# A change to a kernel

A Trainium2 kernel in raw Bass. Each change is traced through the code before it is run; then its result is given, and at the end why.

## The inputs

From the reference program:

~~~python
kernel_name = 'mk_gnn_preln_d4_gnn_r64_111ab1'
~~~

The reference program's inputs, by name, type and shape:

~~~text
x: float32 [100000, 64]
src: int32 [50000]
dst: int32 [50000]
edge_type_16: int32 [50000]
L0_gnn_weight: float32 [16, 64, 64]
L1_gnn_Wl: float32 [3, 64, 64]
L1_gnn_Wr: float32 [3, 64, 64]
L1_gnn_b: float32 [3, 64]
L2_gnn_weight1: float32 [64, 64]
L2_gnn_weight2: float32 [64, 64]
L3_gnn_Wl1: float32 [128, 64]
L3_gnn_bl1: float32 [128]
L3_gnn_Wr1: float32 [128, 64]
L3_gnn_br1: float32 [128]
L3_gnn_att1: float32 [4, 32]
L3_gnn_bias1: float32 [128]
L3_gnn_Wl2: float32 [64, 128]
L3_gnn_bl2: float32 [64]
L3_gnn_Wr2: float32 [64, 128]
L3_gnn_br2: float32 [64]
L3_gnn_att2: float32 [1, 64]
L3_gnn_bias2: float32 [64]
~~~

## The kernel

This version passes the check below. Parts that the changes do not touch are left out, as marked.

~~~python
from contextlib import ExitStack
import numpy as np
import concourse.bass as bass
from concourse import mybir
ALU = mybir.AluOpType
ACT = mybir.ActivationFunctionType
F32 = mybir.dt.float32
F16 = mybir.dt.float16
I32 = mybir.dt.int32
AX_X = mybir.AxisListType.X
P = 128
N = 100000
E = 50000
D = 64
D2 = 2 * D
C = 28
CHUNKS = 14
TURNS = CHUNKS // 2
TILES = C * CHUNKS
# ... lines 20 to 26 left out
NC = 16
NCHUNKS = NT // NC
# ... lines 29 to 48 left out
        self.eng, self.sem, self.n = eng, sem, 0
# ... lines 50 to 58 left out
def build_program(nc, x, src, dst, etype, w0, wl, wr, wb, w1, w2, gwl1, gbl1, gwr1, gbr1, gatt1, gbias1,
                  gwl2, gbl2, gwr2, gbr2, gatt2, gbias2, out):
    with ExitStack() as ctx:
# ... lines 62 to 86 left out
        same, tail, rest = edges("same"), edges("tail"), edges("rest")
# ... lines 88 to 95 left out
        G = sb("G", [P, 2, C * D])
        XB = sb("XB", [P, 2, C * D])
        HH = sb("HH", [P, 2, C * D2])
        R = sb("R", [P, 2, C * D2])
        O = sb("O", [P, 2, C * D2])
        PG = sb("PG", [P, 2, PC * D])
        AT = sb("AT", [P, 2, 512])
        SX = sb("SX", [P, 2, 1024])
        XC = sb("XC", [P, C * D])
        SQ = sb("SQ", [P, C * D])
        IW = sb("IW", [P, 2, C], I32)
        st = sb("st", [P, 4, C])
        fw = sb("fw", [P, 2, 6, HCOLS])
        info = XC[:, 0:LOB * HI * 2].rearrange("p (l h c) -> p l h c", l=LOB, c=2)
# ... lines 110 to 136 left out
        VB = sb("VB", [P, D])
        PS = ctx.enter_context(nc.psum_tensor("PS", [P, 8, 512], F32))
        def sem(name):
            return ctx.enter_context(nc.semaphore(name))
# ... lines 141 to 147 left out
        s_xn = [sem(f"node_rows_loaded{j}") for j in range(7)]
        s_nh, s_nunit, s_nput, s_nadd = sem("node_h_halves"), sem("node_units_made"), sem("node_units_put"), sem("node_rows_added")
        s_nout = [sem(f"node_rows_stored{j}") for j in range(3)]
        s_hot2, s_counted, s_deg = sem("source_one_hots_made"), sem("sources_counted"), sem("out_degree_step")
        s_asked, s_moved = sem("sort_asked_of_pool"), sem("sort_rows_moved")
        s_move, s_place = sem("sort_dma_done"), [sem("records_placed0"), sem("records_placed1")]
        BITS = PAD.bit_length()
        SETUP_ASKS, PASS_ASKS = 3, 2
        g_flat, x_flat = (t.rearrange("p b n -> p (b n)") for t in (G[:], XB[:]))
        record = g_flat[:, 0:4 * TILES].bitcast(I32)
        fields_of = record.rearrange("p (t k) -> p k t", k=4)
        one, zeros, place, as_int = (g_flat[:, (4 + k) * TILES:(5 + k) * TILES] for k in range(4))
        number = x_flat[:, 0:TILES]
        all_sums, before_me, masked = (x_flat[:, TILES + k * P:TILES + (k + 1) * P] for k in range(3))
        few = x_flat[:, TILES + 3 * P:TILES + 3 * P + 8]
        w_record = x_flat[:, TILES + 4 * P:TILES + 4 * P + 4 * C].bitcast(I32)
        w_place = x_flat[:, TILES + 5 * P:TILES + 5 * P + C].bitcast(I32)
        places = place.bitcast(I32)
        s_cols = sem("partition_columns_made")
        s_trans = sem("setup_products_made")
        s_hot, s_binned, s_bins, s_info = sem("one_hots_made"), sem("one_hots_used"), sem("bins_made"), sem("node_info_stored")
        s_pg, s_pst, s_infog = [sem("x_rows_gathered0"), sem("x_rows_gathered1")], [sem("x_rows_stored0"), sem("x_rows_stored1")], sem("info_gathered")
        s_infoc = sem("info_copied")
        s_xc, s_sq, s_var, s_std = sem("ln_centred"), sem("ln_squared"), sem("ln_variance"), sem("ln_deviation")
        s_ld, s_st = [sem("loaded0"), sem("loaded1")], [sem("stored0"), sem("stored1")]
        s_res = [sem("residual_loaded0"), sem("residual_loaded1")]
        s_turned, s_copied = sem("groups_transposed"), sem("transposed_copied")
        s_mult, s_out = sem("groups_multiplied"), sem("products_copied")
        s_ready, s_done = sem("chunk_ready"), sem("chunk_done")
        s_carry = sem("carry_multiplied")
        s_g = [sem("gathered0"), sem("gathered1")]
        s_scan = sem("chunk_scanned")
        s_patch, s_patched = sem("patch_rows_gathered"), sem("patch_rows_scattered")
        s_prep, s_lone = sem("prep_step"), sem("lone_xl2_stored")
        s_exp, s_elu = sem("exponentials_made"), sem("elu_made")
# ... lines 183 to 189 stand in the diff
        SM_STEPS = 17
        s_sc = [sem("output_rows_scattered0"), sem("output_rows_scattered1")]
        s_x, s_xd = [sem(f"x_of_src_loaded{k}") for k in range(3)], sem("x_of_dst_loaded")
        s_h, s_turn, s_at = sem("h_halves_made"), sem("rows_and_types_turned"), sem("turned_rows_copied")
        s_mask, s_mhalf, s_mcopy = sem("mask_halves_made"), sem("message_halves_multiplied"), sem("messages_copied")
        s_unit, s_put = sem("edge_units_made"), sem("edge_units_put")
        s_vars, s_devs, s_scales = sem("edge_variances"), sem("edge_deviations"), sem("edge_scales")
        s_escan, s_chain, s_added = sem("messages_summed"), sem("chain_added"), sem("x_of_dst_added")
        s_norm0, s_lnorm3 = sem("table0_halves_made"), sem("lone3_halves_made")
        s_kept = {name: [sem(f"{name}_stored0"), sem(f"{name}_stored1")] for name in ("lone0", "lone1", "lone2", "lone3", "table0")}
        s_kept_res = sem("resid0_stored")
        s_ecarry, s_first = sem("first_carries_made"), sem("first_tail_rows_gathered")
        s_fnorm, s_fput = sem("first_tail_rows_made"), sem("first_tail_rows_scattered")
        CD = C * D
        ALL = GROUPS * CHUNKS
        def edge_units(v):
            made = [("step0", v), ("back2", v - 3)], [("step1", v - 1), ("sum", v - 1), ("back1", v - 2)], [("step2", v - 2), ("back0", v - 1)]
            return [[(stage, u) for stage, u in part if 0 <= u < ALL] for part in made]
        EDGE_UNITS = [unit for v in range(ALL + 3) for part in edge_units(v) for unit in part]
        UNIT_AT = {unit: n for n, unit in enumerate(EDGE_UNITS)}
        EDGE_RING = 3
        MSG = [O[:, k, CD:CD + 256] for k in range(2)]
        LONE = [[O[:, k, CD + 256 * (n + 1):CD + 256 * (n + 2)] for k in range(2)] for n in range(3)]
        STATS = O[:, 0, CD + 1024:CD + 1024 + 6 * C].rearrange("p (c k) -> p c k", k=6)
        LN_AT = CD + 1024 + 6 * C
        DIFF, DIFF2 = (O[:, 0, LN_AT + k * C:LN_AT + (k + 1) * C] for k in range(2))
        LNS = [[O[:, 0, LN_AT + (2 + 5 * kind + k) * C:LN_AT + (3 + 5 * kind + k) * C] for k in range(5)] for kind in range(3)]
        LAST = [O[:, 1, CD + 1024 + k * D:CD + 1024 + (k + 1) * D] for k in range(2)]
        XS = [XB[:, 0, :], XB[:, 1, :], SQ[:]]
        XD = XC[:]
        ident16, types16 = zeroh[:, 512 - P:], tmp[:].bitcast(F16)[:, 0:TILES]
        INFO = EE[:, 0:2, :].rearrange("p k t -> p (k t)").rearrange("p (t c) -> p t c", c=2)
        def quarters(t, h):
            return t.rearrange("p (a h n) -> p h a n", a=2, h=2)[:, h]
        NORMS = [("h", 0)]
        for i in range(CHUNKS + 2):
            NORMS += [("table0", i - 2)] * (0 <= i - 2 < CHUNKS) + [("h", i + 1)] * (i + 1 < CHUNKS) + [("lone3", i - 1)] * (0 <= i - 1 < CHUNKS)
        NORM_AT = {norm: n for n, norm in enumerate(NORMS)}
        KIND = {"h": 0, "table0": 1, "lone3": 2}
        flat = [t.rearrange("p b n -> p (b n)") for t in (R[:], O[:], PG[:], fw[:].rearrange("p b f k -> p b (f k)"))]
        NW = NC * D
        XN = [flat[0][0:NP_, j * NW:(j + 1) * NW] for j in range(7)]
        HN = [flat[1][0:NP_, j * NW:(j + 1) * NW] for j in range(2)]
        RN = [flat[1][0:NP_, (2 + j) * NW:(3 + j) * NW] for j in range(3)]
        NTURNED = [AT[:, k, 0:4 * NP_] for k in range(2)]
        NLONE = [[SX[:, k, 0:4 * NP_] for k in range(2)], [SX[:, k, 512:512 + 4 * NP_] for k in range(2)],
                 [flat[2][:, k * 512:k * 512 + 4 * NP_] for k in range(2)]]
        NSTATS = flat[1][0:NP_, 5 * NW:5 * NW + 6 * NC].rearrange("p (c k) -> p c k", k=6)
        NLN = [flat[1][0:NP_, 5 * NW + (6 + k) * NC:5 * NW + (7 + k) * NC] for k in range(6)]
# ... lines 239 to 244 stand in the diff
        BANKS = 8
        HOT_COLS = 7
        HOT_BATCHES = TILES // HOT_COLS // 4
        HOT_P = [SX[:].bitcast(F16)[:, b, 0:HOT_COLS * P].rearrange("p (j n) -> p j n", n=P) for b in range(2)]
        HOT_T = [XB[:].bitcast(F16)[:, b, 0:HOT_COLS * TILES].rearrange("p (j n) -> p j n", n=TILES) for b in range(2)]
        HOT_AT = [flat[3][:, b * 2 * HOT_COLS:(b + 1) * 2 * HOT_COLS].rearrange("p (f j) -> p f j", f=2) for b in range(2)]
        SRC_P, SRC_T = EE[:, 8, :], EE[:, 9, :]
        MASKED = [SX[:].rearrange("p b n -> p (b n)"), EE[:, 6:, :].rearrange("p k t -> p (k t)")[:, 0:2048]]
        counts, before = {}, {}
        def plan(phase, **adds):
            for name, n in adds.items():
                before[phase, name] = counts.get(name, 0)
                counts[name] = counts.get(name, 0) + n
        plan("prep", patch=16, carry=1, ln=1)
        LAYERS = [f"layer{k}" for k in range(4)]
        for k, layer in enumerate(LAYERS):
            normed = k >= 2
            plan(layer, ld=TURNS * 16, res=normed * TURNS * 16, st=(1 + normed) * TURNS * 16, tot=TURNS * 16, gath=TURNS * 16 * C,
                 scan=CHUNKS, ready=CHUNKS + 1, group=GROUPS * CHUNKS + 1, done=(CHUNKS + 1) * normed, ln=normed * (CHUNKS + 1), carry=1,
                 patch=(2 + normed) * 16, patched=(1 + normed) * 16)
        plan("att1", ld=TURNS * 16, st=TURNS * 16, gath=TURNS * 16 * C, ready=CHUNKS, group=GROUPS * CHUNKS, patch=16)
        plan("sum1", ld=TURNS * 16, st=TURNS * 16, scan=CHUNKS, ready=CHUNKS + 1, group=GROUPS * CHUNKS + 1, carry=1,
             patch=16, patched=32)
        plan("att2", ld=TURNS * 16, st=TURNS * 16, gath=TURNS * 16 * C, done=CHUNKS, patch=16)
        plan("sum2", ld=2 * TURNS * 16, st=TURNS * 16, scan=CHUNKS, ready=CHUNKS, carry=1, patch=32, patched=16)
        BAR = {name: n for n, name in enumerate(["setup", "bins", "edges", "prep"])}
        for name in LAYERS:
            BAR[name] = len(BAR)
            BAR[name + " patch"] = len(BAR)
        for name in ("att1", "soft1", "sum1", "sum1 patch", "att2", "soft2", "sum2", "sum2 patch"):
            BAR[name] = len(BAR)
        AHEAD = 2
        XL = [t.rearrange("p b n -> p (b n)") for t in (G[:], XB[:])]
        def chunk(t, c, width):
            return t[:, bass.ds(c * width, width)]
        def over(ap, n):
            return ap.unsqueeze(2).broadcast_to([ap.shape[0], ap.shape[1], n])
        def cut(ap, n=D):
            return ap.rearrange("p (m n) -> p m n", n=n)
# ... lines 284 to 298 left out
        def _(sp):
            barrier = Barrier(sp)
            FULL = P - 1
            REST = E - FULL * TILES
            sp.wait_ge(s_fill, 6)
            for to, of in ((dsti, dst), (srci, src), (tmp[:].bitcast(I32), etype)):
                sp.dma_start(to[0:FULL, :], of[0:FULL * TILES].rearrange("(p t) -> p t", t=TILES)).then_inc(s_in, 16)
                sp.dma_start(to[FULL:P, 0:REST], of[FULL * TILES:E].rearrange("(p t) -> p t", p=1)).then_inc(s_in, 16)
# ... lines 307 to 310 left out
            loads += [(SQ[:, 0:D], gwl1), (SQ[:, D:D2], gwr1), (SQ[0:D, D2:2 * D2], gwl2), (SQ[D:P, D2:2 * D2], gwr2)]
            loads += [(BS[:], wb[0:2].unsqueeze(0))]
            loads += [(BG2[:, 0:D], gbl2.unsqueeze(0)), (BG2[:, D:], gbr2.unsqueeze(0))]
            loads += [(attb2[:], gatt2.rearrange("h c -> (h c)").partition_broadcast(P)),
                      (bias2b[:], gbias2.partition_broadcast(P)), (bias1c[:], gbias1.unsqueeze(1)),
                      (lastb[:], wb[2].partition_broadcast(P)), (bl1b[:], gbl1.partition_broadcast(P)), (blc[:, 0:1], gbl1.unsqueeze(1)), (blc[:, 1:2], gbr1.unsqueeze(1))]
            loads += [(ATTD[h * (D2 // HEADS):(h + 1) * (D2 // HEADS), h:h + 1], gatt1[h].unsqueeze(1)) for h in range(HEADS)]
            loads += [(bsc[r * D:(r + 1) * D, k:k + 1], wb[k].unsqueeze(1)) for r in range(2) for k in range(3)]
            loads += [(bsc[r * D:(r + 1) * D, 3:4], gbias2.unsqueeze(1)) for r in range(2)]
# ... lines 320 to 350 left out
            keep("lone0", lone[0], 0, G[:, 0, :])
            for i in range(CHUNKS + 2):
# ... lines 353 to 356 left out
                if 0 <= chained < CHUNKS:
                    sp.wait_ge(s_put, UNIT_AT["back0", GROUPS * chained + GROUPS - 1] + 1)
                    keep("lone1", lone[1], chained, HH[:, chained % 2, 0:CD])
                    sp.wait_ge(s_put, UNIT_AT["back1", GROUPS * chained + GROUPS - 1] + 1)
                    keep("lone2", lone[2], chained, HH[:, chained % 2, CD:])
# ... lines 362 to 368 left out
                if now < CHUNKS:
                    sp.wait_ge(s_h, 2 * now + 2)
                    keep("lone0", lone[0], now, G[:, now % 2, :])
# ... lines 372 to 383 left out
            sp.dma_start(states_l2[ROWS:ROWS + 1, :], XC[0:1, 0:D]).then_inc(s_lone, 16)
# ... lines 385 to 387 left out
            def layer_streams(phase, late, stores, finished, c_of=lambda i: i):
# ... lines 389 to 391 left out
                def store(i, it, b):
# ... lines 393 to 395 left out
                    sp.wait_ge(s_st[b], before[phase, "st"] + 16 * len(stores(0, 0)) * (it + 1))
# ... lines 397 to 414 left out
            def layer_program(k, layer):
                normed = k >= 2
                kept = 1 + normed
                def right_in(i, b):
                    sp.dma_start(cut(HH[:, b, :], D2)[:, :, D:], cut(chunk(table[k], i, CD))).then_inc(s_ld[b], 16)
                def residual_in(i, b):
                    sp.dma_start(XB[:, b, :], chunk(resid[k - 2], i, CD)).then_inc(s_res[b], 16)
                def states_out(i, b):
                    sp.dma_start(chunk(table[k + 1], i, CD), O[:, b, 0:CD]).then_inc(s_st[b], 16)
                    if normed:
                        sp.dma_start(chunk(resid[k - 1], i, CD), XB[:, b, :]).then_inc(s_st[b], 16)
                def stored(b, turns):
                    sp.wait_ge(s_st[b], before[layer, "st"] + 16 * kept * turns)
# ... lines 428 to 464 left out
            def att1_states(i, b):
                sp.dma_start(XB[:, b, :], chunk(table[4], i * (-1) + (CHUNKS - 1), CD)).then_inc(s_ld[b], 16)
# ... lines 467 to 475 left out
            for b in range(2):
                att1_turn(CHUNKS - 2 + b, None, b, more=False)
                sp.wait_ge(s_st[b], before["att1", "st"] + 16 * TURNS)
# ... lines 479 to 482 left out
            def sums(i, it, b, more=True):
                sp.wait_ge(s_scan, before["sum1", "scan"] + 1 + i)
                sp.dma_start(chunk(total_g1, i, 2 * CD), R[:, b, :]).then_inc(s_st[b], 16)
                sp.wait_ge(s_st[b], before["sum1", "st"] + 16 * (it + 1))
# ... lines 487 to 501 left out
            def load_nodes(k):
                sp.dma_start(XN[k % 7], chunk(x_nodes, k, NW)).then_inc(s_xn[k % 7], 16)
            def node_slot(j):
                if 0 <= j - NLAG < NCHUNKS:
                    sp.wait_ge(s_nadd, j - NLAG + 1)
                    sp.dma_start(chunk(out_nodes, j - NLAG, NW), RN[(j - NLAG) % 3]).then_inc(s_nout[(j - NLAG) % 3], 16)
                    if j - NLAG + 7 < NCHUNKS:
                        load_nodes(j - NLAG + 7)
            def dst_rows(i, b):
                sp.dma_start(XB[:, b, :], chunk(table_r2, CHUNKS - 1 - i, CD)).then_inc(s_ld[b], 16)
# ... lines 512 to 515 left out
            for i in range(CHUNKS):
                for j in range(4):
                    node_slot(4 * i + j)
                sp.wait_ge(s_done, before["att2", "done"] + 1 + i)
                sp.dma_start(chunk(xl2, CHUNKS - 1 - i, CD), G[:, i % 2, :]).then_inc(s_st[i % 2], 16)
                if i + 2 < CHUNKS:
                    dst_rows(i + 2, i % 2)
            for b in range(2):
                sp.wait_ge(s_st[b], before["att2", "st"] + 16 * TURNS)
# ... lines 525 to 531 left out
            layer_streams(
                "sum2", lambda c, b: [(G[:, b, :], chunk(xl2, c, CD)), (XB[:, b, :], chunk(resid[2], c, CD))],
# ... lines 534 to 538 left out
        def _(pool):
# ... lines 540 to 552 left out
            pool.iota(XC[:, 0:HI + 1].bitcast(I32), pattern=[[1, HI + 1]], base=0, channel_multiplier=0).then_inc(s_const, 1)
# ... lines 554 to 575 left out
            with pool.If(disorder > 0):
# ... lines 577 to 580 left out
                pool.nop().then_inc(s_moved, 1)
# ... lines 582 to 640 left out
            def gathers(phase, table_, idx, free):
                for i in range(CHUNKS):
# ... lines 643 to 646 left out
                    for j in range(C):
                        gather(G[:, b, j * D:(j + 1) * D], table_, idx[:, at + j:at + j + 1], table_.shape[0] - 1, s_g[b])
# ... lines 649 to 654 left out
            gather(XB[:, 0, 0:D], by_row(resid[0]), at_tail, ROWS - 1, s_first)
            pool.wait_ge(s_fnorm, 1)
            scatter(O[:, 0, 0:D], states[0], to_tail, ROWS - 1, s_fput)
            scatter(XB[:, 0, 0:D], by_row(resid[0]), to_tail, ROWS - 1, s_fput)
            pool.wait_ge(s_fput, 32)
            for k, layer in enumerate(LAYERS):
# ... lines 661 to 665 left out
                gather(HH[:, 0, D:D2], states[k][0:2 * ROWS, :], at_tail, ROWS - 1, s_patch)
                if normed:
                    gather(XB[:, 0, 0:D], by_row(resid[k - 2]), at_tail, ROWS - 1, s_patch)
# ... lines 669 to 675 left out
                if normed:
                    scatter(XB[:, 0, 0:D], by_row(resid[k - 1]), to_tail, ROWS - 1, s_patched)
            after("att1")
            gather(VB[:], states[3], last_tail4, 3 * ROWS - 1, s_patch)
# ... lines 680 to 686 left out
            gather(VB[:], by_row(table_r2), last_tail, ROWS - 1, s_patch)
            gathers("att2", states_l2, dsti, lambda i, it, b: pool.wait_ge(s_st[b], before["att2", "st"] + 16 * it))
# ... lines 689 to 696 left out
            gather(XB[:, 0, 0:D], by_row(resid[2]), at_tail, ROWS - 1, s_patch)
# ... lines 698 to 701 left out
        def _(dve):
# ... lines 703 to 712 left out
            step(dve.memset(HH[:], 0.0))
            step(dve.memset(R[:], 0.0))
            dve.wait_ge(s_const, 5)
            step(cast(iota_h[:], XC[:, 0:HI + 1].bitcast(I32)))
            step(cast(relc[:], XC[:, 0:RELS // 2].bitcast(I32)))
# ... lines 718 to 729 left out
            step(tt(one[:, 1:], number[:, 0:TILES - 1], number[:, 1:], ALU.is_gt))
            step(tt(one[:, 0:1], few[:, 1:2], number[:, 0:1], ALU.is_gt))
            ask(dve.tensor_reduce(few[:, 0:1], one, AX_X, ALU.max))
# ... lines 733 to 738 left out
            with dve.If(disorder > 0):
# ... lines 740 to 744 left out
                with dve.Fori(0, BITS) as bit:
# ... lines 746 to 748 left out
                    step(cast(one, as_int.bitcast(I32)))
                    step(ts(key, key, 1, None, ALU.logical_shift_right))
                    step(ts(as_int, one, -1.0, 1.0, ALU.mult, ALU.add))
                    step(dve.memset(place, 1.0))
                    step(dve.tensor_tensor_scan(out=zeros, data0=place, data1=as_int, initial=0.0, op0=ALU.mult, op1=ALU.add))
# ... lines 754 to 764 left out
                    step(tt(as_int, as_int, one, ALU.mult))
# ... lines 766 to 794 left out
            dve.nop().then_inc(s_keys, 1)
# ... lines 796 to 801 left out
            step(tt(tail[:], dst_f, next_f, ALU.not_equal))
            step(tt(rest[:], dst_f, next_f, ALU.is_equal))
            step(cast(col(JP), same[:, 0:1]))
            step(cast(col(JN), rest[:, TILES - 1:TILES]))
# ... lines 806 to 811 left out
            step(tt(first_tail[:], first_seg[:], tail[:], ALU.mult))
# ... lines 813 to 834 left out
            step(tt(prod, prod, tail[:], ALU.mult))
# ... lines 836 to 840 left out
            dve.nop().then_inc(s_cols, 1)
# ... lines 842 to 855 left out
            step(dve.tensor_tensor_scan(out=inv_in[:], data0=same[:], data1=prod, initial=0.0, op0=ALU.mult, op1=ALU.add))
            dve.nop().then_inc(s_keys, 1)
# ... lines 858 to 860 left out
            dve.nop().then_inc(s_keys, 1)
# ... lines 862 to 893 left out
            dve.nop().then_inc(s_bins, 1)
            barrier()
            def norm(x_in, h_out, n, ln, parts=P):
                xc, sq = cut(XC[0:parts, 0:n * D]), cut(SQ[0:parts, 0:n * D])
                mean, var, dev, inv = (st[0:parts, k, 0:n] for k in range(4))
                step(dve.tensor_reduce(mean, cut(x_in), AX_X, ALU.add))
                step(ts(mean, mean, 1.0 / D, None, ALU.mult))
                tt(xc, cut(x_in), over(mean, D), ALU.subtract).then_inc(s_xc, 1)
# ... lines 902 to 905 left out
                return dve.scalar_tensor_tensor(out=cut(h_out), in0=xc, scalar=0.0, in1=over(inv, D), op0=ALU.max, op1=ALU.mult)
            def scans(out_, in_, flags, initial, width, n=C, backward=False):
                order = slice(None, None, -1) if backward else slice(None)
                for f in range(width) if isinstance(width, int) else width:
                    last = dve.tensor_tensor_scan(out=out_[:, order, f], data0=flags[:, order], data1=in_[:, order, f],
                                                  initial=initial[:, f:f + 1], op0=ALU.mult, op1=ALU.add)
                return last
# ... lines 913 to 940 left out
            def sum_messages(i, fs):
# ... lines 942 to 946 left out
                last = scans(cut(R[:, b, CD:]), cut(R[:, b, 0:CD]), same[:, i * C:(i + 1) * C], LAST[1 - b], fs)
# ... lines 948 to 1020 left out
            step(tt(EE[:, 2, :], EE[:, 2, :], tail[:], ALU.mult))
            step(dve.scalar_tensor_tensor(out=EE[:, 2, :], in0=rest[:], scalar=FAR, in1=EE[:, 2, :], op0=ALU.mult, op1=ALU.add))
# ... lines 1023 to 1026 left out
            step(tt(XB[:, 0, 0:D], XB[:, 0, 0:D], PS[:, 5, 0:D], ALU.add))
            norm(XB[:, 0, 0:D], O[:, 0, 0:D], 1, before["prep", "ln"] + 1).then_inc(s_fnorm, 1)
# ... lines 1029 to 1038 left out
            step(cast(cut(XC[:]), PS[:, 3, 0:D].unsqueeze(1).broadcast_to([P, C, D])))
            dve.nop().then_inc(s_prep, 1)
            barrier()
            def halves(b, n):
                both = cut(HH[:, b, 0:n * D2], D2)
                return both[:, :, 0:D], both[:, :, D:]
            def per_row(array, i, first, n):
                return over(array[:, bass.ds(i * C, C)] if n == C else col(first), D)
            def operands(k, i, b, n):
                r, (left, right) = cut(R[:, b, 0:n * D]), halves(b, n)
# ... lines 1049 to 1053 left out
            def new_state(k, layer, i, b, n):
                o, xb = O[:, b, 0:n * D], XB[:, b, 0:n * D]
                if k == 3:
                    step(tt(cut(o), cut(o), per_row(rs_in, i, RSIN_FT, n), ALU.mult))
                else:
                    step(tt(cut(o), cut(o), lastb[:].unsqueeze(1).broadcast_to([P, n, D]), ALU.add))
# ... lines 1060 to 1063 left out
            for k, layer in enumerate(LAYERS):
                normed = k >= 2
                def gathered(i, it, b):
# ... lines 1067 to 1070 left out
                    if k == 3:
                        step(tt(cut(G[:, b, :]), cut(G[:, b, :]), over(rs_src[:, bass.ds(i * C, C)], D), ALU.mult))
                    scans(cut(R[:, b, 0:CD]), cut(G[:, b, :]), same[:, bass.ds(i * C, C)], R[:, 1 - b, CD - D:CD], D).then_inc(s_scan, 1)
# ... lines 1074 to 1127 left out
            def softmax(heads, X, Y, Z, at):
                pen_f, pen_b, pen = O[:, 0, 0:TILES], O[:, 0, TILES:2 * TILES], O[:, 0, 2 * TILES:3 * TILES]
                step(ts(pen_f, same[:], BIG, -BIG, ALU.mult, ALU.add))
                step(ts(pen_b, rest[:], BIG, -BIG, ALU.mult, ALU.add))
                for h in range(heads):
                    step(dve.tensor_tensor_scan(out=Y[:, h, :], data0=pen_f, data1=X[:, h, :], initial=-BIG, op0=ALU.add, op1=ALU.max))
                    step(dve.tensor_tensor_scan(out=Z[:, h, ::-1], data0=pen_b[:, ::-1], data1=X[:, h, ::-1], initial=-BIG, op0=ALU.add, op1=ALU.max))
# ... lines 1135 to 1139 left out
                step(dve.tensor_tensor_scan(out=row(6), data0=row(0), data1=row(4), initial=-BIG, op0=ALU.add, op1=ALU.max))
                step(dve.tensor_tensor_scan(out=row(7)[:, ::-1], data0=row(1)[:, ::-1], data1=row(5)[:, ::-1], initial=-BIG, op0=ALU.add, op1=ALU.max))
# ... lines 1142 to 1153 left out
                for h in range(heads):
                    step(dve.tensor_tensor_scan(out=Z[:, h, :], data0=same[:], data1=X[:, h, :], initial=0.0, op0=ALU.mult, op1=ALU.add))
# ... lines 1156 to 1162 left out
                step(tt(Y[:, 0:heads, :], Z[:, 0:heads, :], first_tail[:].unsqueeze(1).broadcast_to([P, heads, TILES]), ALU.mult))
# ... lines 1164 to 1167 left out
            step(cast(HH[:, 1, D:D2], VB[:]))
            def spread(phase, i, it, b, to, initial):
                dve.wait_ge(s_ld[b], before[phase, "ld"] + 16 * (it + 1))
                at = bass.ds(back(i) * C, C)
                step(tt(cut(XB[:, b, :]), cut(XB[:, b, :]), over(tail[:, at], D), ALU.mult))
                step(cast(st[:, 0, :], rest[:, at]))
                return scans(to, cut(XB[:, b, :]), st[:, 0, :], initial, D, backward=True)
            def operands1(i, it, b):
                step.reset()
                spread("att1", i, it, b, halves(b, C)[1], HH[:, 1 - b, D:D2]).then_inc(s_ready, 1)
                dve.wait_ge(s_ready, before["att1", "ready"] + 1 + i)
                step(dve.memset(col(SCR), 0.0))
            def scores1(i, it, b):
                dve.wait_ge(s_st[b], before["att1", "st"] + 16 * it)
                step(dve.memset(col(SCR), 0.0))
                for g in range(GROUPS):
# ... lines 1184 to 1189 left out
                    tt(cut(O[:, b, g * 512:(g + 1) * 512], D2), cut(PS[:, 6 + k, :], D2), bl1b[:].unsqueeze(1).broadcast_to([P, G4, D2]),
                       ALU.add).then_inc(s_out, 1)
                dve.wait_ge(s_scored, GROUPS * i + GROUPS)
                step(cast(Ea[:, :, bass.ds(back(i) * C, C)].rearrange("p h j -> p j h"), cut(PS[:, 2 + b, 0:C * HEADS], HEADS)))
# ... lines 1194 to 1206 left out
            def weighted(i, it, b, between=None):
# ... lines 1208 to 1211 left out
                per_head = lambda e: e[:, :, at].rearrange("p h j -> p j h").unsqueeze(3).broadcast_to([P, C, HEADS, D2 // HEADS])
                step(tt(rows4(XL[b]), rows4(XL[b]), per_head(Ea), ALU.mult))
                for g in range(GROUPS):
                    fs = range(g * D2 // GROUPS, (g + 1) * D2 // GROUPS)
                    last = scans(cut(R[:, b, :], D2), cut(XL[b], D2), same[:, at], R[:, 1 - b, 2 * CD - D2:], fs)
                    if g == GROUPS - 1:
                        last.then_inc(s_scan, 1)
                    if between:
                        between(g)
                dve.wait_ge(s_scan, before["sum1", "scan"] + 1 + i)
                tt(rows4(HH[:, b, :]), rows4(R[:, b, :]), per_head(Ec), ALU.mult).then_inc(s_ready, 1)
            def elu(i, b, g, n=G4):
                k = (g + b * GROUPS) % 2
                at = GROUPS * i + g
                dve.wait_ge(s_exp, at + 1)
                step(ts(SX[:, k, 0:n * P], SX[:, k, 0:n * P], 1.0, -1.0, ALU.min, ALU.add))
                dve.wait_ge(s_mult, before["sum1", "group"] + GROUPS * i + g + 1)
                dve.scalar_tensor_tensor(out=AT[:, k, 0:n * P], in0=PS[:, 4 + k, 0:n * P], scalar=bias1c[:], in1=SX[:, k, 0:n * P],
                                         op0=ALU.add, op1=ALU.max).then_inc(s_elu, 1)
            def elus(i, b):
                return lambda g: elu(i, b, g)
            dve.sem_inc(s_elu, AHEAD)
            weighted(0, 0, 0)
            with dve.Fori(0, TURNS - 1) as it:
                weighted(2 * it + 1, it, 1, elus(2 * it, 0))
                weighted(2 * it + 2, it + 1, 0, elus(2 * it + 1, 1))
            weighted(CHUNKS - 1, TURNS - 1, 1, elus(CHUNKS - 2, 0))
            for g in range(GROUPS):
                elu(CHUNKS - 1, 1, g)
            step.reset()
            barrier()
            dve.wait_ge(s_patch, before["sum1", "patch"] + 16)
            dve.wait_ge(s_carry, before["sum1", "carry"] + 1)
            step(tt(R[:, 0, 0:D2], R[:, 0, 0:D2], PS[:, 3, 0:D2], ALU.add))
            tt(cut(HH[:, 0, 0:D2], D2 // HEADS), cut(R[:, 0, 0:D2], D2 // HEADS), over(tz[:, 5, :], D2 // HEADS), ALU.mult).then_inc(s_ready, 1)
# ... lines 1247 to 1253 stand in the diff
                dve.wait_ge(s_xn[k % 7], 16 * (k // 7 + 1))
                for j in range(NC):
                    last = dve.bn_stats(NSTATS[:, j, :], XN[k % 7][:, j * D:(j + 1) * D])
                step(last)
                tt(total_n, NSTATS[:, :, 1], NSTATS[:, :, 4], ALU.add)
                tt(spread_n, NSTATS[:, :, 2], NSTATS[:, :, 5], ALU.add)
                step(tt(diff_n, NSTATS[:, :, 1], NSTATS[:, :, 4], ALU.subtract))
                step(dve.scalar_tensor_tensor(out=diff_n, in0=diff_n, scalar=D / 4.0, in1=diff_n, op0=ALU.mult, op1=ALU.mult))
                tt(spread_n, spread_n, diff_n, ALU.add).then_inc(s_vars, 1)
            def node_scale(k):
                dve.wait_ge(s_devs, first_norm + k + 1)
                if k:
                    dve.wait_ge(s_nh, 2 * k)
                step(dve.reciprocal(inv_n, dev_n))
                dve.scalar_tensor_tensor(out=shift_n, in0=total_n, scalar=-0.5, in1=inv_n, op0=ALU.mult, op1=ALU.mult).then_inc(s_scales, 1)
            def node_add(k):
                dve.wait_ge(s_nput, NODE_AT["back", 2 * k + 1] + 1)
                tt(RN[k % 3], RN[k % 3], XN[k % 7], ALU.add).then_inc(s_nadd, 1)
            def node_slot(j):
                if 0 <= j - 1 < NCHUNKS:
                    node_scale(j - 1)
                if j < NCHUNKS:
                    if j:
                        dve.wait_ge(s_scales, first_norm + j)
                    node_stats(j)
                if 0 <= j - NLAG < NCHUNKS:
                    node_add(j - NLAG)
            def scores2(i, b):
                step.reset()
# ... lines 1283 to 1300 stand in the diff
                dve.tensor_reduce(Eb[:, 0, at], cut(two), AX_X, ALU.add).then_inc(s_done, 1)
                node_slot(4 * i + 3)
            for i in range(CHUNKS):
                scores2(i, i % 2)
            step.reset()
            barrier()
            softmax(1, Eb, Ea, Ec, 8)
            barrier()
            def result(r, o, xb, n, inverse):
                step(tt(cut(o), cut(r), inverse, ALU.mult))
                step(tt(cut(o), cut(o), bias2b[:].unsqueeze(1).broadcast_to([P, n, D]), ALU.add))
                return tt(o, o, xb, ALU.add)
            def weighted2(i, it, b):
                step.reset()
                dve.wait_ge(s_ld[b], before["sum2", "ld"] + 32 * (it + 1))
                at = bass.ds(i * C, C)
                step(tt(cut(G[:, b, :]), cut(G[:, b, :]), over(Eb[:, 0, at], D), ALU.mult))
                scans(cut(R[:, b, 0:CD]), cut(G[:, b, :]), same[:, at], R[:, 1 - b, CD - D:CD], D).then_inc(s_scan, 1)
                dve.wait_ge(s_scan, before["sum2", "scan"] + 1 + i)
                result(R[:, b, 0:CD], O[:, b, 0:CD], XB[:, b, :], C, over(Ec[:, 0, at], D)).then_inc(s_ready, 1)
            paired(dve, TURNS, weighted2)
            step.reset()
            barrier()
            dve.wait_ge(s_patch, before["sum2", "patch"] + 32)
            dve.wait_ge(s_carry, before["sum2", "carry"] + 1)
            step(tt(R[:, 0, 0:D], R[:, 0, 0:D], PS[:, 3, 0:D], ALU.add))
            result(R[:, 0, 0:D], O[:, 0, 0:D], XB[:, 0, 0:D], 1, over(tz[:, 5, 0:1], D)).then_inc(s_sm, 1)
            barrier()
        @block.tensor
        def _(pe):
            barrier = Barrier(pe)
            pe.wait_ge(s_const, 2)
            pe.wait_ge(s_keys, 1)
            pe.wait_ge(s_cols, 1)
            pe.matmul(PS[:, 0, 0:P], cols[:, DF:DF + 1].broadcast_to([P, P]), ident[:], start=True, stop=True).then_inc(s_trans, 1)
            pe.wait_ge(s_w, 16 * WEIGHT_LOADS)
            pe.transpose(PS[:, 1, 0:P], SQ[:, 0:D2], ident[:]).then_inc(s_trans, 1)
            pe.transpose(PS[:, 1, P:2 * P], SQ[:, D2:2 * D2], ident[:]).then_inc(s_trans, 1)
            for k, c in enumerate((PEN_P, PEN_N, CAP_P, CAP_N)):
                pe.matmul(PS[0:HEADS, 2, k * P:(k + 1) * P], cols[:, c:c + 1].broadcast_to([P, HEADS]), ident[:],
# ... lines 1341 to 1367 left out
            def spread(u):
# ... lines 1369 to 1373 left out
                for c in range(G4):
                    for h in range(2):
                        pe.matmul(PS[h * D:(h + 1) * D, u % 2, c * P:(c + 1) * P], G[:, i % 2, (g * G4 + c) * D:(g * G4 + c + 1) * D], ident[:],
                                  start=True, stop=True, skip_group_check=True)
                for c in range(G4):
                    last = pe.matmul(PS[:, 2 + u % 2, c * P:(c + 1) * P], types16[:, u * G4 + c:u * G4 + c + 1].broadcast_to([P, P]), ident16,
                                     start=True, stop=True, skip_group_check=True)
                last.then_inc(s_turn, 1)
            def messages(u, half):
# ... lines 1383 to 1385 left out
                for r in range(RELS // 4):
                    for h in range(2):
                        last = pe.matmul(cut(PS[h * D:(h + 1) * D, 4, 0:256], P), W0[:, half * (RELS // 4) + r, :],
# ... lines 1389 to 1391 left out
            def edge_unit(stage, u):
# ... lines 1393 to 1396 left out
                if stage == "step0":
                    pe.wait_ge(s_at, u + 1)
                    for h in range(2):
                        last = pe.matmul(cut(PS[h * D:(h + 1) * D, bank, 0:256], P), WS[:, 0, 0:D], quarters(AT[:, k, :], h),
# ... lines 1401 to 1405 left out
                else:
                    if stage == "sum":
                        pe.wait_ge(s_mcopy, u + 1)
                        turned = MSG[k]
                    else:
                        pe.wait_ge(s_put, UNIT_AT["step" + stage[4], u] + 1)
                        turned = LONE[int(stage[4])][k]
                    for a in range(2):
                        last = pe.transpose(PS[:, bank, a * P:(a + 1) * P], turned[:, a * P:(a + 1) * P], ident[:])
# ... lines 1415 to 1434 left out
            pe.matmul(PS[:, 3, 0:D], cols[:, SCR:SCR + 1].broadcast_to([P, P]), WG2[:, 0:D], start=True, stop=False)
            pe.matmul(PS[:, 3, 0:D], ones[:], BG2[:, 0:D], start=False, stop=True).then_inc(s_carry, 1)
            barrier()
            def turn(phase, i, b, g, n=G4, freed=None):
# ... lines 1439 to 1442 left out
                for q in range(n):
                    last = pe.transpose(PS[:, 4 + k, q * P:(q + 1) * P], HH[:, b, (g * G4 + q) * D2:(g * G4 + q + 1) * D2], ident[:])
                last.then_inc(s_turned, 1)
            def multiply(phase, i, b, g, weights, bias, width, n=G4, to_bank=None, ready=None):
# ... lines 1447 to 1453 left out
                if bias is not None:
                    pe.matmul(cut(PS[:, 6 + k, 0:n * width], width), ones[:], bias.unsqueeze(1).broadcast_to([1, n, width]), start=True, stop=False, skip_group_check=True)
# ... lines 1456 to 1531 left out
            def node_unit(stage, w):
                n, k = NODE_AT[stage, w], w % 2
                bank, half = n % BANKS, (w % 2) * NW // 2
# ... lines 1535 to 1569 left out
        def _(act):
# ... lines 1571 to 1575 left out
            def square(n, ln, parts=P):
                act.wait_ge(s_xc, ln)
                act.activation(SQ[0:parts, 0:n * D], XC[0:parts, 0:n * D], ACT.Square).then_inc(s_sq, 1)
            def root(n, ln, parts=P):
                act.wait_ge(s_var, ln)
                act.activation(st[0:parts, 2, 0:n], st[0:parts, 1, 0:n], ACT.Sqrt, bias=epsc[0:parts, :], scale=1.0 / D).then_inc(s_std, 1)
# ... lines 1582 to 1585 left out
            def turned(u):
# ... lines 1587 to 1590 left out
                act.copy(AT[:, u % 2, :], PS[:, u % 2, :]).then_inc(s_at, 1)
            def message_out(u):
# ... lines 1593 to 1595 left out
                act.copy(MSG[u % 2], PS[:, 4, 0:256]).then_inc(s_mcopy, 1)
            def put(stage, u):
# ... lines 1598 to 1605 left out
                to = {"sum": R[:, b, 0:CD], "back0": HH[:, b, 0:CD], "back1": HH[:, b, CD:], "back2": O[:, b, 0:CD]}[stage]
# ... lines 1607 to 1611 left out
                act.copy(to[:, g * 256:(g + 1) * 256], of).then_inc(s_put, 1)
# ... lines 1613 to 1621 left out
            def h_half(i, half):
                if i >= 2 and half == 0:
                    act.wait_ge(s_kept["lone0"][i % 2], 16 * (i // 2))
                normal("h", i, half, XS[i % 3], G[:, i % 2, :], s_h)
# ... lines 1626 to 1642 left out
            turned(0)
            for v in range(GROUPS * (CHUNKS + 2)):
                if v + 1 < ALL:
                    turned(v + 1)
# ... lines 1647 to 1664 left out
            def copy(phase, i, b, g, n=G4):
                k = (g + b * GROUPS) % 2
                at = before[phase, "group"] + GROUPS * i + g
                act.wait_ge(s_turned, at + 1)
                act.wait_ge(s_mult, at + 1)
                act.copy(AT[:, k, 0:n * P], PS[:, 4 + k, 0:n * P]).then_inc(s_copied, 1)
# ... lines 1671 to 1690 left out
            for k, layer in enumerate(LAYERS):
                normed = k >= 2
                def free(i, b):
                    act.wait_ge(s_st[b], before[layer, "st"] + ((i - b) * (8 * (1 + normed)) if not isinstance(i, int) else
# ... lines 1695 to 1704 left out
                if normed:
                    products(layer, copy, put)(0, None, 0)
                    body = products(layer, copy, put, norm_before)
# ... lines 1708 to 1712 left out
                else:
                    paired(act, TURNS, products(layer, copy, put))
                barrier()
                copy(layer, CHUNKS, 0, 0, 1)
# ... lines 1717 to 1726 left out
            put_scores = products("att1", copy, score_sums)
            def scores1(i, it, b):
                act.wait_ge(s_g[b], before["att1", "gath"] + 16 * C * (it + 1))
                act.copy(cut(HH[:, b, :], D2)[:, :, 0:D], cut(G[:, b, :])).then_inc(s_left, 1)
# ... lines 1731 to 1743 left out
            def second_operands(phase, i, b, g, n=G4, it=None):
# ... lines 1745 to 1748 left out
                rows_ = cut(PS[:, 6 + k, 0:n * D2], D2)
                act.copy(cut(O[:, b, g * 256:g * 256 + n * D]), rows_[:, :, 0:D])
                act.copy(cut(O[:, b, C * D + g * 256:C * D + g * 256 + n * D]), rows_[:, :, D:]).then_inc(s_out, 1)
            for b in range(2):
                act.sem_inc(s_rows[b], 32)
            def both_steps(i, it, b):
                for g in range(GROUPS + 2):
                    if g < GROUPS:
                        exponential("sum1", i, b, g)
                    if g >= 2:
                        second_operands("sum1", i, b, g - 2, it=it)
            paired(act, TURNS, both_steps)
            barrier()
            exponential("sum1", CHUNKS, 0, 0, 1)
            second_operands("sum1", CHUNKS, 0, 0, 1)
            barrier()
            def node_put(stage, w):
                n, k = NODE_AT[stage, w], w % 2
                bank, half = n % BANKS, (w % 2) * NW // 2
                act.wait_ge(s_nunit, n + 1)
                if stage == "turn":
                    last = act.copy(NTURNED[k], PS[:, bank, 0:4 * NP_])
                elif stage == "back":
                    if w % 2 == 0 and w // 2 >= 3:
                        act.wait_ge(s_nout[w // 2 % 3], 16 * (w // 2 // 3))
                    last = act.copy(RN[w // 2 % 3][:, half:half + NW // 2], PS[0:NP_, bank, 0:NW // 2])
                else:
                    which = int(stage[4])
                    last = act.activation(NLONE[which][k], PS[:, bank, 0:4 * NP_], ACT.Relu if which < 2 else ACT.Identity,
                                          bias=bsc[:, which:which + 1] if which < 2 else bsc[:, 3:4])
                last.then_inc(s_nput, 1)
            def node_root(k):
                act.wait_ge(s_vars, len(NORMS) + k + 1)
                act.activation(NLN[2], NLN[1], ACT.Sqrt, bias=epsc[0:NP_, :], scale=1.0 / D).then_inc(s_devs, 1)
            def node_half(k, half):
                act.wait_ge(s_scales, len(NORMS) + k + 1)
                if k >= 2:
                    act.wait_ge(s_nunit, NODE_AT["turn", 2 * k - 3] + 1)
                for j in range(half * NC // 2, (half + 1) * NC // 2):
# ... lines 1788 to 1798 stand in the diff
                if k + 1 < NCHUNKS:
                    node_half(k + 1, v % 2)
                if v % 2 == 1 and k + 2 < NCHUNKS:
                    node_root(k + 2)
            barrier()
            softmax(Eb, 1, 8)
            barrier()
            barrier()
            barrier()
_INS = ['x', 'src', 'dst', 'edge_type_16', 'L0_gnn_weight', 'L1_gnn_Wl', 'L1_gnn_Wr', 'L1_gnn_b',
        'L2_gnn_weight1', 'L2_gnn_weight2', 'L3_gnn_Wl1', 'L3_gnn_bl1', 'L3_gnn_Wr1', 'L3_gnn_br1',
        'L3_gnn_att1', 'L3_gnn_bias1', 'L3_gnn_Wl2', 'L3_gnn_bl2', 'L3_gnn_Wr2', 'L3_gnn_br2',
        'L3_gnn_att2', 'L3_gnn_bias2']
def kernel(**inputs):
    import concourse.bacc as bacc
    from concourse.bass_utils import run_bass_kernel_spmd
    nc = bacc.Bacc("TRN2", target_bir_lowering=False, num_devices=1)
    arrays, args = {}, []
    for name in _INS:
        a = np.ascontiguousarray(inputs[name])
        arrays[f"in_{name}"] = a
        args.append(nc.dram_tensor(f"in_{name}", a.shape, mybir.dt.from_np(a.dtype), kind="ExternalInput").ap())
    out = nc.dram_tensor("out_nodes", (N, D), F32, kind="ExternalOutput").ap()
    build_program(nc, *args, out)
    return run_bass_kernel_spmd(nc, [arrays], core_ids=[0]).results[0]["out_nodes"]
~~~

## The check

Each version is built for the chip and then run in the instruction-level simulator with its race detector on. The run must end, and the outputs must be finite and agree with the reference within bounds. A version can fail by a data race, a semaphore race, a deadlock, NaN or inf, wrong values, a read of memory that it has not written, or a refusal by the build. The simulator fills memory that was never written with NaN and refuses most reads of bytes that still belong to an earlier tile. The race detector takes semaphore waits and drains, with what follows from them, as order. Queue order serves between TensorE's matmuls and transposes, except in the row-tile case below; on another engine it does not order a compute instruction's write after an earlier compute instruction's read, whatever the distance. It also counts as data races, when nothing orders them, two engines on one PSUM bank and 32-partition quadrant, reads included; two matmuls from different row tiles of one tiling mode into one bank and quadrant; and two Pool instructions in which different Q7 cores both read or both write the same 16 partitions, the cores being counted from each operand's start partition. A wait on an engine's compute instruction covers its earlier compute instructions. Most reads of SBUF or PSUM bytes last written under another tensor's name are refused, padding included.

## Change 1, to the kernel above

~~~diff
--- before.py
+++ after.py
@@ -183,7 +183,7 @@
         s_sums, s_leaky, s_scored = sem("score_sums_copied"), sem("leaky_made"), sem("groups_scored")
         s_sm = sem("softmax_step")
         s_last = sem("last_tails_known")
-        s_scan2 = sem("dst_rows_spread")
+        s_scan2, s_rest = sem("dst_rows_spread"), sem("rest_flags_made")
         s_tot = [sem("totals_stored0"), sem("totals_stored1")]
         s_left = sem("left_halves_copied")
         s_rows = [sem("second_operands_stored0"), sem("second_operands_stored1")]
@@ -239,6 +239,8 @@
         def node_units(v):
             made = [("turn", v), ("step0", v - 1), ("step1", v - 2), ("step2", v - 3), ("back", v - 4)]
             return [(stage, w) for stage, w in made if 0 <= w < NGROUPS]
+        by_feature = lambda t: t.rearrange("p (f t) -> p f t", t=C)
+        REST = [by_feature(SQ[:]), by_feature(flat[1][:, 5 * NW + 12 * NC:5 * NW + 12 * NC + CD])]
         NROUNDS = NGROUPS + 4
         NODE_UNITS = [unit for v in range(NROUNDS) for unit in node_units(v)]
         NODE_AT = {unit: n for n, unit in enumerate(NODE_UNITS)}
@@ -1247,7 +1249,10 @@
             elu(CHUNKS, 0, 0, 1)
             barrier()
             dve.wait_ge(s_patch, before["att2", "patch"] + 16)
-            step(cast(HH[:, 1, 0:D], VB[:]))
+            for k in range(2):
+                step(dve.memset(REST[k], 0.0))
+            dve.nop().then_inc(s_rest, 1)
+            step(cast(by_feature(HH[:, 1, 0:CD])[:, :, 0], VB[:]))
             total_n, spread_n, dev_n, inv_n, shift_n, diff_n = NLN
             first_norm = len(NORMS)
             def node_stats(k):
@@ -1283,18 +1288,20 @@
                 one, two = HH[:, b, 0:CD], HH[:, b, CD:]
                 at = slice((CHUNKS - 1 - i) * C, (CHUNKS - i) * C)
                 dve.wait_ge(s_ld[b], before["att2", "ld"] + 16 * (i // 2 + 1))
-                step(tt(cut(XB[:, b, :]), cut(XB[:, b, :]), over(tail[:, at], D), ALU.mult))
-                step(cast(st[:, 0, :], rest[:, at]))
+                turned = by_feature(XC[:])
+                step(tt(turned, XB[:, b, :].rearrange("p (t f) -> p f t", f=D), tail[:, at].unsqueeze(1).broadcast_to([P, D, C]), ALU.mult))
+                step(dve.scalar_tensor_tensor(out=turned[:, :, C - 1], in0=by_feature(HH[:, 1 - b, 0:CD])[:, :, 0], scalar=rest[:, at.stop - 1:at.stop],
+                                              in1=turned[:, :, C - 1], op0=ALU.mult, op1=ALU.add))
                 node_slot(4 * i)
-                for h in range(2):
-                    last = scans(cut(one), cut(XB[:, b, :]), st[:, 0, :], HH[:, 1 - b, 0:D], range(h * D // 2, (h + 1) * D // 2), backward=True)
-                    if h == 0:
-                        node_slot(4 * i + 1)
-                last.then_inc(s_scan2, 1)
+                dve.wait_ge(s_rest, i + 2)
+                flags = REST[i % 2].rearrange("p f t -> p (f t)")
+                dve.tensor_tensor_scan(out=one[:, ::-1], data0=flags[:, ::-1], data1=XC[:, ::-1], initial=0.0,
+                                       op0=ALU.mult, op1=ALU.add).then_inc(s_scan2, 1)
+                node_slot(4 * i + 1)
                 dve.wait_ge(s_g[b], before["att2", "gath"] + 16 * C * (i // 2 + 1))
                 step(dve.memset(col(SCR), 0.0))
                 dve.wait_ge(s_scan2, i + 1)
-                step(tt(two, G[:, b, :], one, ALU.add))
+                step(tt(cut(two), cut(G[:, b, :]), one.rearrange("p (f t) -> p t f", t=C), ALU.add))
                 step(dve.scalar_tensor_tensor(out=two, in0=two, scalar=0.2, in1=two, op0=ALU.mult, op1=ALU.max))
                 node_slot(4 * i + 2)
                 step(tt(cut(two), cut(two), attb2[:].unsqueeze(1).broadcast_to([P, C, D]), ALU.mult))
@@ -1788,11 +1795,21 @@
                     last = act.activation(HN[k % 2][:, j * D:(j + 1) * D], XN[k % 7][:, j * D:(j + 1) * D], ACT.Relu,
                                           bias=NLN[4][:, j:j + 1], scale=NLN[3][:, j:j + 1])
                 last.then_inc(s_nh, 1)
+            def rest_flags(i):
+                act.wait_ge(s_rest, i + 1)
+                if i >= 2:
+                    act.wait_ge(s_scan2, i - 1)
+                at = (CHUNKS - 1 - i) * C
+                act.copy(REST[i % 2][:, :, 0:C - 1], rest[:, at:at + C - 1].unsqueeze(1).broadcast_to([P, D, C - 1])).then_inc(s_rest, 1)
+            for i in range(2):
+                rest_flags(i)
             node_root(0)
             for half in range(2):
                 node_half(0, half)
             node_root(1)
             for v in range(NROUNDS):
+                if v % 8 == 4 and (v + 12) // 8 < CHUNKS:
+                    rest_flags((v + 12) // 8)
                 for unit in node_units(v):
                     node_put(*unit)
                 k = v // 2
~~~

### Trace

1. Hunks in order.
 - Hunk 1 adds semaphore `s_rest`.
 - Hunk 2 adds `by_feature` (view `p (f t)`, t=28) and `REST`: slot 0 is `SQ`, slot 1 is `flat[1]` (tensor `O`) from `5*NW+12*NC` for `CD` elements.
 - Hunk 3: DVE zeroes both `REST` slots, a nop raises `s_rest`, and the first carry goes to `HH[:, 1, 0:CD]` at t=0 of each feature.
 - Hunk 4: `scores2` writes its product turned into `XC`, folds the carry into t=27, runs one 1792-long reversed scan instead of 64 short ones, and reads `one` turned back. `st` is no longer used here. `node_slot(4*i+1)` now follows the scan.
 - Hunk 5: ScalarE gains `rest_flags(i)`, called for 0 and 1 before `node_root(0)` and then at rounds with `v % 8 == 4`.

2. Hunk 1: does the extra semaphore exceed the budget? The Trainium skill (kernel development overview) gives 256 per NeuronCore. The printed `sem(...)` calls count to about 110, with some left out. One more is a small growth, and no printed line points to the limit.

3. Hunk 2, extents. `NW` = 16*64 = 1024, so `5*NW` = 5120 and `12*NC` = 192. Slot 1 covers 5312 to 7104. `flat[1]` holds 2*28*128 = 7168, so it fits. `HN` ends at 2048, `RN` at 5120, `NSTATS` at 5216, and the last `NLN` (k=5) ends at 5120+12*16 = 5312. The new slot starts exactly there. No overlap.

4. Is `SQ`, `XC` or that part of `O` still in use elsewhere during att2? `SQ` and `XC` are used by `norm`/`square` in the layers, which end at barriers; the node path uses `bn_stats` and `NLN` instead. `O[:, 1, 1728:3520]` was last filled by `second_operands` in sum1 and stored to DRAM. Its final store wait is on a left-out line. On the printed side, DVE passes a barrier and then `dve.wait_ge(s_patch, before["att2", "patch"] + 16)`, whose gather reads `table_r2`, one target of those stores; the passing kernel also reuses `O` for `RN` in this phase. All writes stay under the names `SQ`, `O`, `XC` and `HH`, so no foreign-name read arises. `sp` has its own local `REST`, confined to that function; DVE and ACT see the list.

5. Hunk 3, first handshake. `step(dve.memset(REST[k], 0.0))` twice, then `dve.nop().then_inc(s_rest, 1)`. The Trainium skill's PSUM page warns that an increment on a nop does not signal completion of a preceding engine instruction. The class behind `step` is left out, but its uses (`step(tt(...))` followed directly by a dependent read) show it waits on the instruction's own semaphore. The nop therefore comes after completed memsets, and that warning is met.

6. Does the new carry write match its reader? `cast(by_feature(HH[:, 1, 0:CD])[:, :, 0], VB[:])` writes [128, 64] at step 28. At i=0, b=0, the reader is `by_feature(HH[:, 1 - b, 0:CD])[:, :, 0]`, the same elements. Nothing else in that half is read before scan 1 overwrites it.

7. Hunk 4, arithmetic. The old scan at t=27 computed `rest[27]*initial + x`. The new code puts `rest[:, at.stop - 1]*carry + x` into `turned[:, :, 27]`, and the flag there stays 0 from the memset because ACT copies only `0:C-1`. Reversed order runs f=63,t=27 down to f=63,t=0, then f=62,t=27, where flag 0 drops the former feature's state. For t=0..26 the state is `rest[t]*state + x[t]`. The same values result. The next chunk takes t=0 of each feature as its carry, which is what the old `HH[:, 1-b, 0:D]` meant.

8. Shapes. `turned` is [128,64,28]; `XB` rearranged `p (t f) -> p f t` matches; `tail[:, at].unsqueeze(1)` broadcasts to [P, D, C]. `cut(two)` and `cut(G)` are [128,28,64], and `one` as `p (f t) -> p t f` is [128,28,64]. The scalar `rest` is [P,1]; the vector-engine page of the Trainium skill lets a pointer scalar have its own dtype. All are SBUF operands starting at partition 0.

9. DVE hazards on itself. Does `XC` at i+1 get overwritten while scan i reads it? `dve.wait_ge(s_scan2, i + 1)` inside `scores2(i)` stands before the next trip's `tt`. The scan's inputs in `XC` come from two `step`ped writes. The scan writes `HH[:, b, 0:CD]`; its earlier readers, the `tt` of i-2 and the carry read of i-1, were both `step`ped. The carry read at i follows the `s_scan2 >= i` wait of trip i-1. Ordered throughout.

10. Hunk 5, counts. The nop gives 1; `rest_flags(0)` waits 1 and makes 2; `rest_flags(1)` waits 2 and makes 3. DVE waits `i + 2`: 2 at i=0, 8 at i=6, 15 at i=13, which is the nop plus copies 0..i. Each ACT copy waits for the former, so no other increment can stand in. Slot reuse: `rest_flags(2)` waits `s_scan2 >= 1` (scan 0, the former reader of slot 0); `rest_flags(13)` waits 12 (scan 11, slot 1). This closes the cross-engine WAR.

11. Are all 14 flags made? v=4 gives (16)//8 = 2, v=12 gives 3, v=92 gives 13, v=100 gives 14, which is refused. `NT` is left out; 100000 rows over at most 128 partitions need at least 782 row columns, hence at least 49 chunks, and with two halves each at least 98 groups plus 4 rounds. Round 92 exists.

12. Can ACT's wait for scan i-2 close a cycle? `rest_flags(i)` stands at v = 8i-12. Before it, ACT has done `node_root` up to 4i-5, which needs `node_stats(4i-5)` in slot 4(i-2)+3, the end of `scores2(i-2)`, after scan i-2. So the new wait asks for nothing later than what ACT already needed. For i=2: `node_root(3)` at v=3 needs slot 3, past scan 0.

13. Can DVE's wait for flags i close one? It stands after `node_slot(4i)`, whose `node_scale(4i-1)` needs `node_root(4i-1)`, done at v = 8i-5, later than v = 8i-12. The copy was therefore already issued. At i=0 and 1 the flags precede all node work and need only the nop. Moving `node_slot(4i+1)` after the scan delays it only behind a scan whose inputs are already present. No cycle.

14. ACT copy legality: output [P,64,27] in SBUF, input broadcast over a zero step, static indices. `rest` is not rewritten in this phase by any printed line. The old `st` write has no other reader here.

15. Weighing. No fault was found. The riskiest new access is ACT rewriting `REST[i % 2]` while DVE scans it; `act.wait_ge(s_scan2, i - 1)` and `dve.wait_ge(s_rest, i + 2)` close both directions. What remains uncertain is the left-out end of the sum1 stores from `O`. The forecast is that the version passes.

Verdict before the run: it passes the check (chance of passing: 88 in 100).

### Result

The version passed the check.

## Why change 1 passed

A near version deadlocked:

~~~text
DeadlockException: Deadlock detected!
simulate(): machine quiescent with 17 timeline(s) still parked — deadlock:
  Core 0: ACT waits for DVE, DVE waits for ACT.
  The program has branches, so an instruction said to be still to come may never run.
  Core 0: ACT is stuck at I-39326 (TensorCopy, kernel.py:1803): dst_rows_spread (Sem177) is 10 
~~~

From that version to this one:

~~~diff
--- before.py
+++ after.py
@@ -1809,6 +1809,6 @@
             node_root(1)
             for v in range(NROUNDS):
-                if v % 7 == 0 and 2 <= v // 7 + 1 < CHUNKS:
-                    rest_flags(v // 7 + 1)
+                if v % 8 == 4 and (v + 12) // 8 < CHUNKS:
+                    rest_flags((v + 12) // 8)
                 for unit in node_units(v):
                     node_put(*unit)
~~~

The fragile place is where the in-order ScalarE queue meets `rest_flags(i)`, whose `act.wait_ge(s_scan2, i - 1)` needs scan i-2. DVE reaches that scan only after `node_slot(4*(i-2))`, which itself needs ScalarE work. `if v % 8 == 4 and (v + 12) // 8 < CHUNKS:` puts flags i at round 8i-12. By then ScalarE has passed `node_root(4i-5)`, whose statistics come from slot 4(i-2)+3, after scan i-2. The wait therefore asks for nothing new.

The near version ran flags i at round 7(i-1). Calls 2 to 11 passed and `dst_rows_spread` stood at 10, so the stuck call is i=12, waiting for 11 at round 77. The roots done by then reach 39, which promises only slot 39, after the tenth scan.

The eleventh scan follows `node_slot(40)`. Its `node_scale(39)` is already served by round 75. Likely DVE is held in `node_add(40 - NLAG)`, whose last "back" copy is in round 85-2·NLAG. `NLAG` is not printed; 4 fits, since that copy then belongs to round 77, behind the blocked `rest_flags(12)`.

The deciding rule comes from the code's waits and in-order queues; the message names the ACT and DVE cycle.

On a chip. No chip run of this version is shown, and a pass in the simulator leaves that open.

The trace in hindsight. The forecast was right. Step 12 decided it: round 8i-12 comes after `node_root(4i-5)`, so scan i-2 is already implied. Step 13 closes the opposite direction through the root done at 8i-5.

Step 13 left out the `node_add` wait in `node_slot(4i)`, and at i=13 the `node_scale(51)` it relies on runs only if `NCHUNKS`, whose value is not printed, exceeds 51; the argument survives, because DVE gets past flags i as soon as that copy is issued, and step 12 shows ScalarE is not held before it.

Step 4 leaned on left-out store waits, and its remark on `RN` supports little, since `RN` ends at 5120 and the new slot starts at 5312. Step 5 inferred what `step` does, and step 2 the semaphore total. The pass settles these for the simulator and the build only.

To carry over. When work paced by one loop is inserted into another engine's in-order queue with a different period, compute for every trip, especially the late ones, whether its wait is already implied by the waits before it; a spacing of 7 rounds against a pace of 8 drifts until it deadlocks.
